# A change to a kernel

A Trainium2 kernel in raw Bass. Each change is traced through the code before it is run; then its result is given, and at the end why.

## The inputs

From the reference program:

~~~python
kernel_name = 'mk_flamingo_gated_d2_seqx_r4_91dbd7'
~~~

The reference program's inputs, by name, type and shape:

~~~text
x: float32 [2, 1024, 256]
ctx_1024: float32 [2, 77, 256]
g_xattn: float32 [2]
g_ffn: float32 [2]
L0_xattn_Wq: float32 [256, 256]
L0_xattn_bq: float32 [256]
L0_xattn_Wk: float32 [256, 256]
L0_xattn_bk: float32 [256]
L0_xattn_Wv: float32 [256, 256]
L0_xattn_bv: float32 [256]
L0_xattn_Wo: float32 [256, 256]
L0_xattn_bo: float32 [256]
L0_ffn_Wr: float32 [256, 8]
L0_ffn_br: float32 [8]
L0_ffn_W1: float32 [8, 256, 1024]
L0_ffn_b1: float32 [8, 1024]
L0_ffn_W2: float32 [8, 1024, 256]
L0_ffn_b2: float32 [8, 256]
L1_xattn_Wq: float32 [256, 256]
L1_xattn_bq: float32 [256]
L1_xattn_Wk: float32 [256, 256]
L1_xattn_bk: float32 [256]
L1_xattn_Wv: float32 [256, 256]
L1_xattn_bv: float32 [256]
L1_xattn_Wo: float32 [256, 256]
L1_xattn_bo: float32 [256]
L1_ffn_router_weight: float32 [8, 256]
L1_ffn_router_bias: float32 [8]
L1_ffn_gate_up_proj: float32 [8, 1024, 256]
L1_ffn_gate_up_proj_bias: float32 [8, 1024]
L1_ffn_down_proj: float32 [8, 256, 512]
L1_ffn_down_proj_bias: float32 [8, 256]
~~~

## The kernel

This version passes the check below. Parts that the changes do not touch are left out, as marked.

~~~python
from contextlib import ExitStack
import numpy as np
import concourse.bass as bass
from concourse import mybir
F32 = mybir.dt.float32
R32 = mybir.dt.float32r
I32 = mybir.dt.int32
U32 = mybir.dt.uint32
ALU = mybir.AluOpType
ACT = mybir.ActivationFunctionType
AX = mybir.AxisListType
P = 128
LAYERS = 2
B, SEQ, D = 2, 1024, 256
N = B * SEQ
NT = N // P
KD = D // P
H, DH, S = 16, 16, 77
HC = P // DH
SC = 512
FLAT = H * S
NCH = -(-FLAT // P)
# ... lines 23 to 25 left out
E = 8
TOPK = (2, 4)
# ... lines 28 to 30 left out
MT = tuple(N * k // P + E - 1 for k in TOPK)
IDLE = E - 1
SPARE = (E + IDLE) * P
ROW = D + E
# ... lines 35 to 38 left out
GROUPS = ((0, 4), (4, 8), (8, NCH))
def first_head(c):
    return c * P // S
def build_program(nc, a):
    with ExitStack() as ctx:
        def sb(name, shape, dt=F32):
            return ctx.enter_context(nc.sbuf_tensor(name, shape, dt))
        def sem(name):
            return ctx.enter_context(nc.semaphore(name))
# ... lines 48 to 54 left out
        ident = sb("ident", [P, P])
        tri = sb("tri", [P, P])
        ones = sb("ones", [P, P])
# ... lines 58 to 82 left out
        bo = sb("bo", [P, LAYERS, D])
        br = sb("br", [P, LAYERS, E])
# ... lines 85 to 92 left out
        xt = sb("xt", [P, 4, D])
        x2 = sb("x2", [P, 4, D + 4])
        rows = sb("rows", [P, 4, ROW])
        xn = sb("xn", [P, 2, D])
# ... lines 97 to 100 left out
        probs = sb("probs", [P, 2, NCH * P])
        probsT = sb("probsT", [P, NCH * P])
        top = sb("top", [P, H])
        rden = sb("rden", [P, H])
        ob = sb("ob", [P, D])
        oT = sb("oT", [P, D])
        xg = sb("xg", [P, 2, D])
        x2T = sb("x2T", [P, D])
        st1, mv1, rs1 = sb("st1", [P, 6]), sb("mv1", [P, 2]), sb("rs1", [P, 2])
        st2, mv2, rs2 = sb("st2", [P, 6]), sb("mv2", [P, 2]), sb("rs2", [P, 2])
        logits = sb("logits", [P, E])
# ... lines 112 to 117 left out
        mask = sb("mask", [P, 2, E])
        seen = sb("seen", [P, 2, E])
        slots = sb("slots", [P, E])
# ... lines 121 to 123 left out
        ysb = sb("ysb", [P, 2, 4, D])
# ... lines 125 to 142 left out
        sig_s = probsT[:, 0:512]
        GH = SC // 2
        hT_hi = sb("hT_hi", [P, WIDE], R32)
        hT_lo = sb("hT_lo", [P, WIDE], R32)
# ... lines 147 to 154 stand in the diff
            "p (a b) -> p a b", b=d)
        tab_f = row_of(1, 0, max(MT))
        tab = sb("tab", [1, TAB, max(MT)], I32)
# ... lines 158 to 168 left out
        ps = ctx.enter_context(nc.psum_tensor("ps", [P, 8, SC], F32))
        (params_loaded, wkv_loaded, consts_made, small_made, gates_ready, bo_scaled,
         wq_hi_done, wq_lo_done, kT_ready, kT_done, kT_hi_done, kT_lo_done, keys_done, v_ready,
         v_done, v_stored, v_flat, v_blocks_done) = [sem(n) for n in (
# ... lines 173 to 176 left out
        x_loaded = [sem(f"x_loaded{r}") for r in range(4)]
        (stats1, moments1, var1, rstd1, xn_done, xnT_ready, xT_hi_done, xT_lo_done, q_ready,
# ... lines 179 to 182 left out
         code_done, seen_done, count_ready, slots_done, slot_k_done, slot_f_done, slot_done) = [
            sem(n) for n in (
# ... lines 185 to 193 left out
        x2_stored = [sem(f"x2_stored{r}") for r in range(4)]
        scattered = [sem(f"scattered{r}") for r in range(4)]
        (total_ready, seen_zero, table_step, table_ready, zeros_stored, gates_passed) = [
            sem(n) for n in ("total_ready", "seen_zero", "table_step", "table_ready",
                             "zeros_stored", "gates_passed")]
        results_loaded = [sem(f"results_loaded{r}") for r in range(2)]
        (below_done, expw_done, rsum_done, share_done, added) = [sem(n) for n in (
            "below_done", "expw_done", "rsum_done", "share_done", "added")]
        out_stored = [sem(f"out_stored{r}") for r in range(4)]
# ... lines 203 to 209 stand in the diff
                "y_at_done", "mT_ready", "mT_hi_done", "mT_lo_done", "hid_ready", "hid_dve",
                "hid_act", "gate_done", "sig_done", "up_done", "glu_done", "glu_hid", "hT_ready",
                "hT_hi_done", "hT_lo_done", "y_ready", "y_done")]
        def need(eng, s, count):
            if isinstance(count, int) and count <= 0:
                return
            eng.wait_ge(s, count)
        def gate(eng, s, count):
            if isinstance(count, int) and count <= 0:
                return
# ... lines 220 to 239 stand in the diff
                return None
            return Tile(j, s - lag)
# ... lines 242 to 264 stand in the diff
        MBASE = [0, MT[0]]
        HBASE = [0, KH[0] // 4 * MT[0]]
# ... lines 267 to 273 left out
        SCORE_BANK, PT_BANK = 2, 5
# ... lines 275 to 281 left out
        def _(sp):
# ... lines 283 to 295 left out
            def values(l):
                whole = FLAT // P
                for b in range(B):
                    n = l * B + b
                    sp.wait_ge(v_done, n + 1)
                    sp.dma_start(flat_values[l, b].rearrange("h s d -> s h d"),
                                 vals[:, :, :]).then_inc(v_stored, 16)
                    sp.wait_ge(v_stored, 16 * (n + 1))
# ... lines 304 to 307 left out
                    sp.dma_start(flat_v[0:FLAT - whole * P, whole, :],
                                 src[whole * P:FLAT]).then_inc(v_flat, 16)
            def load_results(t, cl):
                K = TOPK[cl]
                gate(sp, added, adds(cl, t.at - 1) if cl or t.c > 1 or t.at is not t.c else 0)
                sp.dma_start(x2in[:, t.par, :], tile_of(attended[cl][bass.ds(t.at, 1)])
                             ).then_inc(results_loaded[t.par], 16)
                src = results[cl][SPARE:].rearrange("(k t p) d -> t p k d", k=K, p=P)
# ... lines 316 to 323 stand in the diff
                for e in range(E):
                    c = sp.value_load(cnt_i[0:1, e:e + 1], min_val=0, max_val=N)
                    sp.dma_start(dispatched[l][bass.ds(c + e * REGION, P), :],
# ... lines 327 to 334 stand in the diff
                    before = MBASE[l] if isinstance(t.at, int) and t.at < 4 \
                        else t.at + (MBASE[l] - 3)
                    gate(sp, mT_ready, before)
                    gate(sp, y_at_done, before)
# ... lines 339 to 342 left out
                loops = (MT[l] - 4) // 4
                with sp.Fori(0, loops) as j:
                    for u in range(4):
                        load(Tile(j, 4 + u))
                for t in range(4 + 4 * loops, MT[l]):
# ... lines 348 to 354 stand in the diff
                sp.dma_start(split_bias[part].rearrange("e n -> (e n)").rearrange(
                    "(p n) -> p n", p=P), t[:, :].bitcast(F32)).then_inc(bias_stored, 16)
            with sp.Fori(0, NT // 4 - 1) as j:
                for u in range(4):
                    t = Tile(j, 4 + u)
                    gate(sp, x2_done, t.at - 3)
                    sp.dma_start(xt[:, t.slot, :], tile_of(x_tiles[bass.ds(t.at, 1)])
                                 ).then_inc(x_loaded[t.slot], 16)
# ... lines 363 to 386 left out
            for r in range(4):
                sp.wait_ge(out_stored[r], 16 * (NT // 4))
        @block.gpsimd
        def _(pool):
# ... lines 391 to 396 left out
            def load_raw(e):
# ... lines 398 to 403 stand in the diff
                pool.tensor_scalar(w_hi[:, slot, :], raw[:, :], 1.0, 1.0, ALU.mult,
                                   ALU.mult).then_inc(hi_done, 1)
                gate(pool, hi_done, e + 1)
                pool.tensor_tensor(w_lo[:, slot, :], raw[:, :], w_hi[:, slot, :].bitcast(F32),
                                   ALU.subtract).then_inc(split_done, 1)
# ... lines 409 to 455 left out
            for k, s in enumerate(scattered + y_scattered):
                pool.dma_start(idle_part(k), idle_rows[:, :]).then_inc(s, HEAD_START)
            pool.wait_ge(params_loaded, 16 * 8)
            pool.tensor_scalar(b_hi[:, :], braw[:, :], 1.0, 1.0, ALU.mult,
                               ALU.mult).then_inc(bias_split, 1)
            pool.wait_ge(bias_split, 1)
            pool.tensor_tensor(b_lo[:, :], braw[:, :], b_hi[:, :].bitcast(F32),
# ... lines 463 to 491 stand in the diff
                        gate(pool, code_done, T + 1)
                        gate(pool, rows_done, T + 1)
                        for k in range(TOPK[l]):
                            pool.indirect_dma_start(
                                out=dispatched[l], out_offset=bass.IndirectOffsetOnAxis(
# ... lines 497 to 502 stand in the diff
                    if t := row_tile(l, j, s, 2):
                        G = t.at + MBASE[l]
                        gate(pool, y_at_done, G + 1)
# ... lines 506 to 514 stand in the diff
                            tab[0:1, n, bass.ds(t.at, 1)], min_val=lo, max_val=hi)
                        flags = [read(SPLIT0, 0, 1), read(SPLIT1, 0, 1)]
                        nxt = read(NEXT, 1, LAYERS * E - 1)
                        after = read(LOAD, 2, LAYERS * E - 1)
                        for slot in range(2):
                            with pool.If(flags[slot]):
                                split(slot, nxt)
                                gate(pool, split_done, nxt + 1)
# ... lines 523 to 533 stand in the diff
            pool.wait_ge(table_ready, 1)
# ... lines 535 to 541 left out
            pool.wait_ge(raw_loaded, 16 * (LAYERS * E + 1))
        @block.scalar
        def _(act):
            for r in range(4):
                act.sem_inc(x2_stored[r], HEAD_START)
            act.wait_ge(params_loaded, 16 * 8)
            act.activation(tgates[:, :], gates[:, :], ACT.Tanh).then_inc(gates_ready, 1)
            act.activation(wq_hi[:, :, :, :], wq[:, :, :, :], ACT.Copy).then_inc(wq_hi_done, 1)
# ... lines 550 to 553 left out
            def combine_weights(at, cl):
                C = at + NT * cl
                need(act, share_done, C)
                need(act, rsum_done, C)
                need(act, below_done, C + 1)
# ... lines 559 to 584 stand in the diff
                            act.activation(q_hi[:, c, :], ps[:, 1, c * P:(c + 1) * P],
# ... lines 586 to 606 stand in the diff
                        need(act, x2_done, T + 1)
                        need(act, best_kept, T + 1)
                        act.dma_start(tile_of(attended[l][bass.ds(Z.at, 1)]), x2[:, Z.slot, :]
                                      ).then_inc(x2_stored[Z.slot], 16)
                attention_steps(act, step)
            def experts(l):
                halves = KH[l] // 4
                def row_part(t):
                    need(act, hid_ready, (t.at + MBASE[l]) * 2)
                    need(act, mT_ready, t.at + MBASE[l] + 1)
                    act.activation(xT_hi[:, :], ps[:, 0, 0:D], ACT.Copy).then_inc(mT_hi_done, 1)
# ... lines 618 to 627 stand in the diff
                            need(act, hT_ready, h_t.at * halves + (HBASE[l] + h + 1))
                            act.activation(hT_hi[:, h * SC:(h + 1) * SC], ps[:, 3 + h, :],
                                           ACT.Copy).then_inc(hT_hi_done, 1)
                    if t and l == 0:
                        need(act, hT_ready, t.at * 2)
                        need(act, hid_ready, t.at * 2 + 2)
                        act.activation(hid[:, SC:WIDE], ps[:, 2, :], ACT.Relu
                                       ).then_inc(hid_act, 1)
                    if t and l == 1:
                        need(act, glu_hid, t.at * 2)
                        for h in range(2):
                            half = slice(h * GH, (h + 1) * GH)
                            need(act, gate_done, t.at * 2 + (h + 1))
                            act.activation(sig_s[:, half], gate_s[:, half], ACT.Sigmoid,
                                           scale=1.702).then_inc(sig_done, 1)
                    if n:
                        row_part(n)
# ... lines 645 to 653 left out
        def _(dve):
# ... lines 655 to 698 left out
            def combine(t, cl):
                K, C = TOPK[cl], t.at + NT * cl
# ... lines 701 to 711 left out
                for k in range(K):
                    if k:
                        dve.wait_ge(added, adds(cl, t.at) + k)
                    prev = xt[:, t.slot, :] if k else x2in[:, t.par, 0:D]
                    dve.scalar_tensor_tensor(
                        out=xt[:, t.slot, :], in0=ysb[:, t.par, k, :], scalar=share[:, k:k + 1],
                        in1=prev, op0=ALU.mult, op1=ALU.add).then_inc(added, 1)
            def attention(l):
                K = TOPK[l]
                def first_moments(A):
                    T = A.at + NT * l
                    if l == 0:
                        need(dve, x_loaded[A.slot], (A.quad + 1) * 16)
                    else:
                        combine(A, 0)
# ... lines 727 to 732 stand in the diff
                    a_cols, n_a = HPB * S, full * HPB
                    banks = ps[:, SCORE_BANK:SCORE_BANK + full, 0:a_cols].rearrange(
                        "p b (h s) -> p b h s", h=HPB)
                    last = ps[:, SCORE_BANK + full, 0:rest * S].rearrange(
                        "p (h s) -> p h s", h=rest)
                    top_a = top[:, 0:n_a].rearrange("p (b h) -> p b h", b=full)
                    need(dve, scores_ready, T + 1)
                    dve.tensor_reduce(top_a, banks, AX.X, ALU.max).then_inc(max_done, 1)
                    dve.tensor_reduce(top[:, n_a:H], last, AX.X, ALU.max).then_inc(max_done, 1)
                    need(dve, pT_ready, T * 3 - 3)
                    need(dve, max_done, T * 2 + 2)
                    dve.tensor_tensor(
                        probs[:, Q.par, 0:n_a * S].rearrange("p (b h s) -> p b h s", b=full,
                                                             h=HPB),
                        banks, over(top_a, 3, S), ALU.subtract
                    ).then_inc(shifted_part, 1)
                    dve.tensor_tensor(
                        probs[:, Q.par, n_a * S:FLAT].rearrange("p (h s) -> p h s", h=rest),
                        last, over(top[:, n_a:H], 2, S), ALU.subtract
                    ).then_inc(shifted, 1)
                def choose(R, Z):
# ... lines 754 to 765 stand in the diff
                        dve.max(best[:, :], logits[:, :]).then_inc(best_done, 1)
                        gate(dve, best_done, T + 1)
                        dve.max_index(best_at[:, :], best[:, :], logits[:, :]
# ... lines 769 to 792 left out
                    if R:
                        need(dve, chosen_done, T + 1)
                        dve.tensor_reduce(mask[:, R.par, :], chosen[:, R.slot, :, 0:K], AX.X,
                                          ALU.add).then_inc(mask_done, 1)
                        dve.tensor_tensor(
                            ranked[:, :, 0:K], chosen[:, R.slot, :, 0:K],
                            over(rank_rows[:, 0:K], 1, E),
                            ALU.mult).then_inc(ranked_done, 1)
# ... lines 801 to 805 left out
                    if R:
                        need(dve, mask_done, T + 1)
                        need(dve, seen_done, T)
                        dve.tensor_tensor(seen[:, 1 - R.par, :], seen[:, R.par, :],
                                          mask[:, R.par, :], ALU.add).then_inc(seen_done, 1)
                        need(dve, ranked_done, T + 1)
                        dve.tensor_reduce(ranks[:, :], ranked[:, :, 0:K], AX.X,
                                          ALU.add).then_inc(ranks_done, 1)
                        need(dve, ranks_done, T + 1)
                        dve.tensor_scalar(rows[:, R.slot, D:ROW], ranks[:, :],
# ... lines 816 to 822 stand in the diff
                        dve.tensor_tensor(xT_lo[:, :], ps[:, 0, 0:D], xT_hi[:, :].bitcast(F32),
# ... lines 824 to 829 stand in the diff
                            dve.scalar_tensor_tensor(
# ... lines 831 to 843 stand in the diff
                        need(dve, pv_ready, TF + 1)
                        dve.reciprocal(rden[:, :].rearrange("p (h o) -> p h o", o=1),
                                       out[:, :, DH:DV]).then_inc(rden_done, 1)
                        need(dve, oT_ready, TF)
                        need(dve, rden_done, TF + 1)
                        dve.tensor_tensor(ob[:, :].rearrange("p (h d) -> p h d", h=H),
# ... lines 850 to 859 stand in the diff
                            out=x2[:, F.slot, 0:D], in0=ps[:, 7, 0:D], scalar=tgates[:, l:l + 1],
                            in1=xg[:, F.par, :], op0=ALU.mult, op1=ALU.add
                        ).then_inc(x2_done, 1)
# ... lines 863 to 876 stand in the diff
            steps = [0]
            def table(l):
                M = MT[l]
# ... lines 880 to 930 left out
            def experts(l):
# ... lines 932 to 935 left out
                def row_part(t, place):
                    G = t.at + MBASE[l]
# ... lines 938 to 947 stand in the diff
                    place = place_of(n) if n else None
                    if h_t:
                        for h in range(halves):
                            need(dve, hT_hi_done, h_t.at * halves + (HBASE[l] + h + 1))
                            dve.tensor_tensor(
                                hT_lo[:, h * SC:(h + 1) * SC], ps[:, 3 + h, :],
                                hT_hi[:, h * SC:(h + 1) * SC].bitcast(F32), ALU.subtract
                            ).then_inc(hT_lo_done, 1)
                    if t and l == 0:
                        need(dve, hT_ready, t.at * 2)
                        need(dve, hid_ready, t.at * 2 + 1)
                        dve.tensor_scalar(hid[:, 0:SC], ps[:, 1, :], 0.0, None, ALU.max
                                          ).then_inc(hid_dve, 1)
                    if t and l == 1:
                        for h in range(2):
                            T = t.at * 2 + h
                            half = slice(h * GH, (h + 1) * GH)
                            need(dve, hid_ready, T + (MBASE[1] * 2 + 1))
                            dve.tensor_scalar(gate_s[:, half], ps[:, 1 + h, 0:GH], 7.0, None,
                                              ALU.min).then_inc(gate_done, 1)
                            dve.tensor_scalar(up_s[:, half], ps[:, 1 + h, GH:2 * GH], 7.0, -7.0,
                                              ALU.min, ALU.max).then_inc(up_done, 1)
                            need(dve, sig_done, T + 1)
                            dve.tensor_tensor(gate_s[:, half], gate_s[:, half],
                                              sig_s[:, half], ALU.mult).then_inc(glu_done, 1)
                            if h == 0:
                                need(dve, hT_ready, t.at + HBASE[1])
                            need(dve, glu_done, T + 1)
                            dve.scalar_tensor_tensor(
                                out=hid[:, half], in0=up_s[:, half], scalar=1.0,
                                in1=gate_s[:, half], op0=ALU.add, op1=ALU.mult
                            ).then_inc(glu_hid, 1)
                    if n:
                        row_part(n, place)
# ... lines 982 to 1000 left out
        def _(pe):
            def keys_values(l):
# ... lines 1003 to 1007 left out
                for b in range(B):
                    for c in range(KD):
                        n = (l * B + b) * KD + c
                        need(pe, kT_done, n - 1)
                        for k in range(KD):
                            mm = pe.matmul(ps[:, n % 2, 0:S], wkv[:, l, 0, k, c * P:(c + 1) * P],
# ... lines 1014 to 1016 left out
                    for k in range(KD):
                        mm = pe.matmul(ps[0:S, 2, 0:D], ctxT[:, b, k, :], wkv[:, l, 1, k, :],
# ... lines 1019 to 1023 left out
            def transposed(bank, src, ready):
                for c in range(KD):
                    mm = pe.transpose(ps[:, bank, c * P:(c + 1) * P],
                                      src[:, c * P:(c + 1) * P], ident[:, :])
                mm.then_inc(ready, 1)
            def split_product(out, terms, start=True, stop=True):
                for n, (l_hi, l_lo, r_hi, r_lo) in enumerate(terms):
                    for m, (lhs, rhs) in enumerate(((l_hi, r_hi), (l_hi, r_lo), (l_lo, r_hi))):
                        mm = pe.matmul(out, lhs, rhs, start=start and n == 0 and m == 0,
                                       stop=stop and n == len(terms) - 1 and m == 2)
                return mm
            def attention(l):
                def scores(Q):
                    T = Q.at + NT * l
                    batch = Q.at // (NT // B)
                    need(pe, shifted, T)
                    need(pe, q_lo_done, T * 2 + 2)
                    for c, h, n in pieces:
                        at = (h - c * HC) * S
                        keys = [key[:, bass.ds(batch, 1), c, at:at + n * S].rearrange(
                            "p a n -> p (a n)") for key in (key_hi, key_lo)]
                        mm = split_product(
# ... lines 1046 to 1070 stand in the diff
                                (wq_hi[:, l, k, c * P:(c + 1) * P],
                                 wq_lo[:, l, k, c * P:(c + 1) * P],
                                 xT_hi[:, k * P:(k + 1) * P], xT_lo[:, k * P:(k + 1) * P])
# ... lines 1074 to 1083 stand in the diff
                                    ps[:, 7, at:at + SPAN * DV], probsT[:, c * P:(c + 1) * P],
                                    v_blocks[:, bass.ds(batch, 1), c, :].rearrange(
# ... lines 1086 to 1101 stand in the diff
                                           wo[:, l, k, :], start=k == 0, stop=k == KD - 1)
# ... lines 1103 to 1119 stand in the diff
                pe.wait_ge(slots_done, NT * (l + 1))
                pe.wait_ge(seen_done, NT * (l + 1))
                pe.matmul(ps[:, 0, 0:E], ones[:, :], seen[:, 0, :], start=True,
                          stop=True).then_inc(total_ready, 1)
            def experts(l):
                def row_part(t):
                    G = t.at + MBASE[l]
                    need(pe, mT_lo_done, G)
                    pe.wait_ge(rows_loaded[t.slot], (t.quad + (uses(l, t.slot) + 1)) * 16)
# ... lines 1129 to 1133 left out
                def first_product(t, slot, expert):
                    T = t.at
                    pe.wait_ge(split_done, expert + (l * E + 1))
                    pe.wait_ge(bias_loaded, (expert + (l * E + 1)) * 16)
# ... lines 1138 to 1163 left out
                def hidden_transposes(t):
                    halves = KH[l] // 4
                    need(pe, hT_lo_done, t.at * halves + HBASE[l])
                    for h in range(halves):
                        if l == 0:
                            need(pe, (hid_dve, hid_act)[h], t.at + 1)
                        for c in range(4):
                            if l == 1 and c % 2 == 0:
                                need(pe, glu_hid, t.at * 2 + (c // 2 + 1))
                            mm = pe.transpose(ps[:, 3 + h, c * P:(c + 1) * P],
# ... lines 1174 to 1176 left out
                def step(j, s):
                    t, n, h_t, y_t = [row_tile(l, j, s, lag) for lag in (0, -1, 1, 2)]
                    slot = look_up(t, SLOT, 1) if t else None
                    expert = look_up(t, EXPERT, E - 1) if t else None
                    y_slot = look_up(y_t, SLOT, 1) if y_t else None
                    if y_t:
                        second_product(y_t, y_slot)
                    if h_t:
                        hidden_transposes(h_t)
                    if t:
                        first_product(t, slot, expert)
                    if n:
                        row_part(n)
# ... lines 1190 to 1245 left out
~~~

## The check

Each version is built for the chip and then run in the instruction-level simulator with its race detector on. The run must end, and the outputs must be finite and agree with the reference within bounds. A version can fail by a data race, a semaphore race, a deadlock, NaN or inf, wrong values, a read of memory that it has not written, or a refusal by the build. The simulator fills memory that was never written with NaN and refuses most reads of bytes that still belong to an earlier tile.

## Change 1, to the kernel above

~~~diff
--- before.py
+++ after.py
@@ -147,8 +147,8 @@
         xm = sb("xm", [P, 4, ROW])
         wq = xm[:, :, :].rearrange("p a b -> p (a b)")[:, 0:LAYERS * KD * D].rearrange(
             "p (l k n) -> p l k n", l=LAYERS, k=KD)
-        y = ysb[:, 0]
-        y_at = sb("y_at", [P, 4], U32)
+        y = ysb[:, :].rearrange("p a b c -> p (a b) c")
+        y_at = sb("y_at", [P, 8], U32)
         TAB = 8
         ROWAT, EXPERT, SLOT, SPLIT0, SPLIT1, NEXT, LOAD, PLACE = range(TAB)
         row_of = lambda n, c0, d: probs[0:1, n, c0:c0 + E * max(MT)].rearrange(
@@ -203,7 +203,7 @@
         raw_loaded, hi_done, split_done, bias_split, bias_stored, bias_loaded = [sem(n) for n in (
             "raw_loaded", "hi_done", "split_done", "bias_split", "bias_stored", "bias_loaded")]
         rows_loaded = [sem(f"rows_loaded{r}") for r in range(4)]
-        y_scattered = [sem(f"y_scattered{r}") for r in range(4)]
+        y_scattered = [sem(f"y_scattered{r}") for r in range(8)]
         (y_at_done, mT_ready, mT_hi_done, mT_lo_done, hid_ready, hid_dve, hid_act, gate_done,
          sig_done, up_done, glu_done, glu_hid, hT_ready, hT_hi_done, hT_lo_done, y_ready, y_done) = [
             sem(n) for n in (
@@ -220,20 +220,23 @@
             eng.wait_ge(s, count)
             eng.sem_inc(gates_passed, 1)
         class Tile:
-            def __init__(self, j, const):
+            def __init__(self, j, const, unroll=4):
                 self.c = const
                 self.slot = const % 4
-                self.at = const if j is None else j * 4 + const
+                self.slot8 = const % 8
                 self.par = const % 2
-                self.quad = const // 4 if j is None else j + const // 4
-                self.pair = const // 2 if j is None else j * 2 + const // 2
+                self.at, self.pair, self.quad, self.oct = [
+                    const // n if j is None else j * (unroll // n) + const // n
+                    for n in (1, 2, 4, 8)]
+        LAGS = 6
+        LOOPS = (NT - LAGS) // 4
         def attention_steps(eng, step):
-            for s in range(4):
+            for s in range(LAGS):
                 step(None, s)
-            with eng.Fori(0, NT // 4 - 1) as j:
+            with eng.Fori(0, LOOPS) as j:
                 for u in range(4):
-                    step(j, 4 + u)
-            for s in range(NT, NT + 4):
+                    step(j, LAGS + u)
+            for s in range(LAGS + 4 * LOOPS, NT + LAGS):
                 step(None, s)
         def stage(j, s, lag):
             if j is None and not 0 <= s - lag < NT:
@@ -242,23 +245,25 @@
         def expert_steps(eng, l, step):
             for s in range(3):
                 step(None, s)
-            loops = (MT[l] - 4) // 4
+            loops = (MT[l] - 4) // 8
             with eng.Fori(0, loops) as j:
-                for u in range(4):
+                for u in range(8):
                     step(j, 3 + u)
-            for s in range(4 * loops + 3, MT[l] + 2):
+            for s in range(8 * loops + 3, MT[l] + 2):
                 step(None, s)
         def row_tile(l, j, s, lag):
             if j is None and not 0 <= s - lag < MT[l]:
                 return None
-            return Tile(j, s - lag)
+            return Tile(j, s - lag, 8)
         def scatter_count(l, r, quad):
             return quad * (16 * TOPK[l]) + (l * (16 * TOPK[0] * (NT // 4)) + HEAD_START)
         def idle_part(k):
             at = E * REGION + k % IDLE * P
             return dispatched[k // IDLE][at:at + P, :]
-        def uses(l, r):
-            return sum(len(range(r, MT[x], 4)) for x in range(l))
+        def uses(l, r, ring=4):
+            return sum(len(range(r, MT[x], ring)) for x in range(l))
+        def y_count(l, t):
+            return t.oct * 16 + (uses(l, t.slot8, 8) * 16 + HEAD_START)
         def adds(cl, at):
             return at * TOPK[cl] + cl * NT * TOPK[0]
         HEAD_START = 16
@@ -316,8 +321,9 @@
                 sp.dma_start(ysb[:, t.par, 0:K, :], src[bass.ds(t.at, 1)].rearrange(
                     "a p k d -> (a p) k d")).then_inc(results_loaded[t.par], 16)
             def results_there(l):
+                for r in range(8):
+                    sp.wait_ge(y_scattered[r], 16 * uses(l + 1, r, 8) + HEAD_START)
                 for r in range(4):
-                    sp.wait_ge(y_scattered[r], 16 * uses(l + 1, r) + HEAD_START)
                     sp.wait_ge(x2_stored[r], 16 * (l + 1) * (NT // 4) + HEAD_START)
             def experts(l):
                 sp.wait_ge(table_ready, l + 1)
@@ -327,8 +333,9 @@
                                  zero_rows[:, :]).then_inc(zeros_stored, 16)
                 for r in range(4):
                     sp.wait_ge(scattered[r], scatter_count(l, r, NT // 4))
-                    sp.wait_ge(y_scattered[r], uses(l, r) * 16 + HEAD_START)
-                sp.wait_ge(zeros_stored, 16 * (LAYERS * IDLE - 8 + E * (l + 1)))
+                for r in range(8):
+                    sp.wait_ge(y_scattered[r], uses(l, r, 8) * 16 + HEAD_START)
+                sp.wait_ge(zeros_stored, 16 * (LAYERS * IDLE - 12 + E * (l + 1)))
                 def load(t):
                     at = sp.value_load(tab[0:1, ROWAT, bass.ds(t.at, 1)], min_val=0,
                                        max_val=E * REGION + (IDLE - 1) * P)
@@ -348,7 +355,7 @@
                     load(Tile(None, t))
             values(0)
             sp.wait_ge(consts_made, 1)
-            for k in range(8, LAYERS * IDLE):
+            for k in range(12, LAYERS * IDLE):
                 sp.dma_start(idle_part(k), idle_rows[:, :]).then_inc(zeros_stored, 16)
             for part, t in enumerate((b_hi, b_lo)):
                 sp.wait_ge(bias_split, part + 1)
@@ -398,6 +405,7 @@
                 pool.dma_start(raw[:, :], tile_of(a["weights"][bass.ds(e, 1)])
                                ).then_inc(raw_loaded, 16)
             def split(slot, e):
+                gate(pool, bias_loaded, e * 16)
                 pool.dma_start(w_bias[:, slot, :].bitcast(F32), split_bias[:, bass.ds(e, 1), :]
                                .rearrange("h a n -> h (a n)")).then_inc(bias_loaded, 16)
                 gate(pool, raw_loaded, (e + 1) * 16)
@@ -463,29 +471,18 @@
                                ALU.subtract).then_inc(bias_split, 1)
             pool.wait_ge(bo_scaled, LAYERS)
             def attention(l):
-                def moments(A, T, mom, mv, rs, var, rstd, norm):
-                    need(pool, norm, T)
+                def normalise(out, rows_in, T, mom, mv, rs, var, rstd, norm):
                     need(pool, mom, T + 1)
                     pool.tensor_tensor(rs[:, 0:1], mv[:, 1:2], eps_col[:, :],
                                        ALU.add).then_inc(var, 1)
                     need(pool, var, T + 1)
                     pool.tensor_tensor(rs[:, 1:2], rs[:, 0:1], minus_half[:, :],
                                        ALU.pow).then_inc(rstd, 1)
+                    gate(pool, rstd, T + 1)
+                    pool.tensor_scalar(out, rows_in, mv[:, 0:1], rs[:, 1:2], ALU.subtract,
+                                       ALU.mult).then_inc(norm, 1)
                 def step(j, s):
-                    A, Q, F, _, Z = [stage(j, s, lag) for lag in range(5)]
-                    if A:
-                        moments(A, A.at + NT * l, moments1, mv1, rs1, var1, rstd1, xn_done)
-                    if Q:
-                        T = Q.at + NT * l
-                        if l == 0:
-                            need(pool, x_loaded[Q.slot], (Q.quad + 1) * 16)
-                        else:
-                            need(pool, added, adds(0, Q.at + 1))
-                        need(pool, x2_done, T - 1)
-                        pool.tensor_tensor(xg[:, Q.par, :], xt[:, Q.slot, :], bo[:, l, :],
-                                           ALU.add).then_inc(xg_done, 1)
-                    if F:
-                        moments(F, F.at + NT * l, moments2, mv2, rs2, var2, rstd2, rows_done)
+                    A, _, S2, F, _, _, Z = [stage(j, s, lag) for lag in range(LAGS + 1)]
                     if Z:
                         T = Z.at + NT * l
                         gate(pool, slot_done, T + 1)
@@ -497,6 +494,24 @@
                                     ap=slot_at[:, Z.slot, k:k + 1], axis=0),
                                 in_=rows[:, Z.slot, :], in_offset=None
                             ).then_inc(scattered[Z.slot], 16)
+                    if S2:
+                        T = S2.at + NT * l
+                        if l == 0:
+                            need(pool, x_loaded[S2.slot], (S2.quad + 1) * 16)
+                        else:
+                            need(pool, added, adds(0, S2.at + 1))
+                        need(pool, x2_done, T - 1)
+                        pool.tensor_tensor(xg[:, S2.par, :], xt[:, S2.slot, :], bo[:, l, :],
+                                           ALU.add).then_inc(xg_done, 1)
+                    if A:
+                        T = A.at + NT * l
+                        gate(pool, xnT_ready, T - 1)
+                        normalise(xn[:, A.par, :], xt[:, A.slot, :], T, moments1, mv1, rs1, var1,
+                                  rstd1, xn_done)
+                    if F:
+                        gate(pool, scattered[F.slot], scatter_count(l, F.slot, F.quad))
+                        normalise(rows[:, F.slot, 0:D], x2[:, F.slot, 0:D], F.at + NT * l,
+                                  moments2, mv2, rs2, var2, rstd2, rows_done)
                 attention_steps(pool, step)
             def experts(l):
                 def step(j, s):
@@ -506,9 +521,9 @@
                         gate(pool, y_done, G + 1)
                         pool.indirect_dma_start(
                             out=results[l], out_offset=bass.IndirectOffsetOnAxis(
-                                ap=y_at[:, t.slot:t.slot + 1], axis=0),
-                            in_=y[:, t.slot, :], in_offset=None
-                        ).then_inc(y_scattered[t.slot], 16)
+                                ap=y_at[:, t.slot8:t.slot8 + 1], axis=0),
+                            in_=y[:, t.slot8, :], in_offset=None
+                        ).then_inc(y_scattered[t.slot8], 16)
                     t = row_tile(l, j, s, 1)
                     if t and not (j is None and t.c == 0):
                         read = lambda n, lo, hi: pool.value_load(
@@ -523,11 +538,11 @@
                                 load_raw(after)
                                 pool.nop()
                 expert_steps(pool, l, step)
+            attention(0)
             pool.wait_ge(bias_stored, 32)
             split(0, 0)
             pool.wait_ge(split_done, 1)
             load_raw(1)
-            attention(0)
             split(1, 1)
             pool.wait_ge(split_done, 2)
             load_raw(2)
@@ -559,26 +574,28 @@
                 act.activation(expw[:, 0:TOPK[cl]], below[:, 0:TOPK[cl]], ACT.Exp,
                                accum_out=wsum[:, :]).then_inc(expw_done, 1)
             def attention(l):
+                def copy_probs(n, TF):
+                    c0, c1 = GROUPS[n]
+                    need(act, pT_ready, TF * 3 + (n + 1))
+                    act.activation(probsT[:, c0 * P:c1 * P],
+                                   ps[:, PT_BANK + n % 2, 0:(c1 - c0) * P],
+                                   ACT.Copy).then_inc(pT_copied, 1)
                 def step(j, s):
-                    A, Q, F, R, Z = [stage(j, s, lag) for lag in range(5)]
+                    A, Q, S2, F, R, _, Z = [stage(j, s, lag) for lag in range(LAGS + 1)]
                     if Q:
                         T = Q.at + NT * l
                         need(act, q_ready, T)
                         need(act, xnT_ready, T + 1)
                         act.activation(xT_hi[:, :], ps[:, 0, 0:D], ACT.Copy
                                        ).then_inc(xT_hi_done, 1)
+                    if F:
+                        TF = F.at + NT * l
+                        need(act, pv_ready, TF)
+                        for n in range(2):
+                            copy_probs(n, TF)
                     if A and l:
                         combine_weights(A.at, 0)
-                    if F:
-                        T = F.at + NT * l
-                        need(act, pv_ready, T)
-                        for n, (c0, c1) in enumerate(GROUPS):
-                            need(act, pT_ready, T * 3 + n + 1)
-                            act.activation(probsT[:, c0 * P:c1 * P],
-                                           ps[:, PT_BANK + n % 2, 0:(c1 - c0) * P],
-                                           ACT.Copy).then_inc(pT_copied, 1)
                     if Q:
-                        T = Q.at + NT * l
                         need(act, scores_ready, T)
                         need(act, q_ready, T + 1)
                         for c in range(KD):
@@ -586,21 +603,22 @@
                                            ACT.Identity, bias=bq[:, l, c:c + 1]
                                            ).then_inc(q_hi_done, 1)
                     if F:
-                        T = F.at + NT * l
-                        need(act, proj_ready, T)
-                        need(act, oT_ready, T + 1)
-                        act.activation(oT[:, :], ps[:, 1, 0:D], ACT.Copy).then_inc(oT_copied, 1)
+                        copy_probs(2, TF)
                     if R:
-                        T = R.at + NT * l
-                        need(act, logits_ready, T)
-                        need(act, x2T_ready, T + 1)
+                        TR = R.at + NT * l
+                        need(act, logits_ready, TR)
+                        need(act, x2T_ready, TR + 1)
                         act.activation(x2T[:, :], ps[:, 0, 0:D], ACT.Copy
                                        ).then_inc(x2T_copied, 1)
-                    if Q:
-                        T = Q.at + NT * l
+                    if F:
+                        need(act, proj_ready, TF)
+                        need(act, oT_ready, TF + 1)
+                        act.activation(oT[:, :], ps[:, 1, 0:D], ACT.Copy).then_inc(oT_copied, 1)
+                    if S2:
+                        T = S2.at + NT * l
                         need(act, shifted, T + 1)
-                        act.activation(probs[:, Q.par, 0:FLAT], probs[:, Q.par, 0:FLAT], ACT.Exp,
-                                       scale=(DH ** -0.5 if l == 0 else 1.0)
+                        act.activation(probs[:, S2.par, 0:FLAT], probs[:, S2.par, 0:FLAT],
+                                       ACT.Exp, scale=(DH ** -0.5 if l == 0 else 1.0)
                                        ).then_inc(exp_done, 1)
                     if Z:
                         T = Z.at + NT * l
@@ -618,10 +636,9 @@
                 def step(j, s):
                     t, n, h_t, y_t = [row_tile(l, j, s, lag) for lag in (0, -1, 1, 2)]
                     if y_t:
-                        need(act, y_scattered[y_t.slot],
-                             y_t.quad * 16 + (uses(l, y_t.slot) * 16 + HEAD_START))
+                        need(act, y_scattered[y_t.slot8], y_count(l, y_t))
                         need(act, y_ready, y_t.at + (MBASE[l] + 1))
-                        act.activation(y[:, y_t.slot, :], ps[:, 5, 0:D], ACT.Copy
+                        act.activation(y[:, y_t.slot8, :], ps[:, 5, 0:D], ACT.Copy
                                        ).then_inc(y_done, 1)
                     if h_t:
                         for h in range(halves):
@@ -727,6 +744,7 @@
                         need(dve, added, adds(0, A.at + 1))
                     dve.bn_stats(st1[:, :], xt[:, A.slot, :]).then_inc(stats1, 1)
                     gate(dve, stats1, T + 1)
+                    gate(dve, xn_done, T)
                     dve.bn_aggr(mv1[:, :], st1[:, :]).then_inc(moments1, 1)
                 def softmax_shift(Q):
                     T = Q.at + NT * l
@@ -754,12 +772,12 @@
                     if R:
                         T = R.at + NT * l
                         need(dve, logits_ready, T + 1)
-                        dve.tensor_tensor(logits[:, :], ps[:, 0, D:D + E], br[:, l, :],
+                        dve.tensor_tensor(logits[:, :], ps[:, 1, D:D + E], br[:, l, :],
                                           ALU.add).then_inc(logits_done, 1)
                     if Z:
                         TZ = Z.at + NT * l
                         need(dve, count_ready, TZ + 1)
-                        dve.tensor_tensor(slots[:, :], ps[:, 0, D + E:D + 2 * E],
+                        dve.tensor_tensor(slots[:, :], ps[:, 1, D + E:D + 2 * E],
                                           region_base[:, :], ALU.add).then_inc(slots_done, 1)
                     if R:
                         gate(dve, logits_done, T + 1)
@@ -816,7 +834,8 @@
                                           token_ids[:, bass.ds(R.at, 1)], None, ALU.add
                                           ).then_inc(code_done, 1)
                 def step(j, s):
-                    A, Q, F, R, Z = [stage(j, s, lag) for lag in range(5)]
+                    A, Q, S2, F, _, C, Z = [stage(j, s, lag) for lag in range(LAGS + 1)]
+                    choose(C, Z)
                     if Q:
                         T = Q.at + NT * l
                         need(dve, xT_hi_done, T + 1)
@@ -824,6 +843,8 @@
                                           ALU.subtract).then_inc(xT_lo_done, 1)
                     if A:
                         first_moments(A)
+                    if S2:
+                        softmax_shift(S2)
                     if Q:
                         need(dve, q_hi_done, T * 2 + 2)
                         for c in range(KD):
@@ -831,13 +852,6 @@
                                 out=q_lo[:, c, :], in0=ps[:, 1, c * P:(c + 1) * P],
                                 scalar=bq[:, l, c:c + 1], in1=q_hi[:, c, :].bitcast(F32),
                                 op0=ALU.add, op1=ALU.subtract).then_inc(q_lo_done, 1)
-                    if A:
-                        TA = A.at + NT * l
-                        need(dve, xnT_ready, TA - 1)
-                        need(dve, rstd1, TA + 1)
-                        dve.tensor_scalar(xn[:, A.par, :], xt[:, A.slot, :], mv1[:, 0:1],
-                                          rs1[:, 1:2], ALU.subtract, ALU.mult
-                                          ).then_inc(xn_done, 1)
                     if F:
                         TF = F.at + NT * l
                         out = ps[:, 7, 0:H * DV].rearrange("p (h d) -> p h d", h=H)
@@ -850,10 +864,8 @@
                                           out[:, :, 0:DH],
                                           over(rden[:, :], 2, DH),
                                           ALU.mult).then_inc(o_done, 1)
-                    if Q:
-                        softmax_shift(Q)
-                    if F:
-                        need(dve, x2_stored[F.slot], F.quad * 16 + (l * (NT // 4) * 16 + HEAD_START))
+                        need(dve, x2_stored[F.slot],
+                             F.quad * 16 + (l * (NT // 4) * 16 + HEAD_START))
                         need(dve, xg_done, TF + 1)
                         need(dve, proj_ready, TF + 1)
                         dve.scalar_tensor_tensor(
@@ -863,14 +875,8 @@
                         need(dve, x2_done, TF + 1)
                         dve.bn_stats(st2[:, :], x2[:, F.slot, 0:D]).then_inc(stats2, 1)
                         gate(dve, stats2, TF + 1)
+                        gate(dve, rows_done, TF)
                         dve.bn_aggr(mv2[:, :], st2[:, :]).then_inc(moments2, 1)
-                    choose(R, Z)
-                    if F:
-                        need(dve, scattered[F.slot], scatter_count(l, F.slot, F.quad))
-                        need(dve, rstd2, TF + 1)
-                        dve.tensor_scalar(rows[:, F.slot, 0:D], x2[:, F.slot, 0:D], mv2[:, 0:1],
-                                          rs2[:, 1:2], ALU.subtract, ALU.mult
-                                          ).then_inc(rows_done, 1)
                 dve.memset(seen[:, 0, :], 0.0).then_inc(seen_zero, 1)
                 dve.wait_ge(seen_zero, l + 1)
                 attention_steps(dve, step)
@@ -938,10 +944,9 @@
                     need(dve, mT_hi_done, G + 1)
                     dve.tensor_tensor(xT_lo[:, :], ps[:, 0, 0:D], xT_hi[:, :].bitcast(F32),
                                       ALU.subtract).then_inc(mT_lo_done, 1)
-                    gate(dve, y_scattered[t.slot],
-                         t.quad * 16 + (uses(l, t.slot) * 16 + HEAD_START))
+                    gate(dve, y_scattered[t.slot8], y_count(l, t))
                     gate(dve, rows_loaded[t.slot], (t.quad + (uses(l, t.slot) + 1)) * 16)
-                    dve.tensor_copy(y_at[:, t.slot:t.slot + 1],
+                    dve.tensor_copy(y_at[:, t.slot8:t.slot8 + 1],
                                     xm[:, t.slot, bass.ds(place + D, 1)]).then_inc(y_at_done, 1)
                 def step(j, s):
                     t, n, h_t = [row_tile(l, j, s, lag) for lag in (0, -1, 1)]
@@ -1046,25 +1051,28 @@
                             ps[:, SCORE_BANK + h // HPB, h % HPB * S:(h % HPB + n) * S],
                             [(q_hi[:, c, :], q_lo[:, c, :], *keys)])
                     mm.then_inc(scores_ready, 1)
+                def transpose_probs(F, n):
+                    c0, c1 = GROUPS[n]
+                    need(pe, pT_copied, (F.at + NT * l) * 3 + (1 if n == 2 else 0))
+                    for c in range(c0, c1):
+                        mm = pe.transpose(ps[:, PT_BANK + n % 2, (c - c0) * P:(c - c0 + 1) * P],
+                                          probs[:, F.par, c * P:(c + 1) * P], ident[:, :])
+                    mm.then_inc(pT_ready, 1)
                 def step(j, s):
-                    _, Q, F, R, Z = [stage(j, s, lag) for lag in range(5)]
+                    _, Q, S2, F, R, C, _ = [stage(j, s, lag) for lag in range(LAGS + 1)]
+                    if S2:
+                        scores(S2)
                     if Q:
                         T = Q.at + NT * l
-                        need(pe, best_done, T - 2)
                         need(pe, xn_done, T + 1)
                         transposed(0, xn[:, Q.par, :], xnT_ready)
                     if F:
                         TF = F.at + NT * l
                         need(pe, exp_done, TF + 1)
-                        for n, (c0, c1) in enumerate(GROUPS):
-                            need(pe, pT_copied, TF * 3 + (1 if n == 2 else 0))
-                            for c in range(c0, c1):
-                                mm = pe.transpose(
-                                    ps[:, PT_BANK + n % 2, (c - c0) * P:(c - c0 + 1) * P],
-                                    probs[:, F.par, c * P:(c + 1) * P], ident[:, :])
-                            mm.then_inc(pT_ready, 1)
+                        transpose_probs(F, 0)
+                        transpose_probs(F, 1)
                     if Q:
-                        need(pe, oT_copied, T - 1)
+                        need(pe, best_done, T - 3)
                         need(pe, xT_lo_done, T + 1)
                         for c in range(KD):
                             mm = split_product(ps[:, 1, c * P:(c + 1) * P], [
@@ -1074,10 +1082,11 @@
                                 for k in range(KD)])
                         mm.then_inc(q_ready, 1)
                     if F:
+                        transpose_probs(F, 2)
                         need(pe, x2_done, TF)
                         batch = F.at // (NT // B)
                         for n, (c0, c1) in enumerate(GROUPS):
-                            need(pe, pT_copied, TF * 3 + n + 1)
+                            need(pe, pT_copied, TF * 3 + (n + 1))
                             for c in range(c0, c1):
                                 at = first_head(c) * DV
                                 mm = pe.matmul(
@@ -1086,16 +1095,15 @@
                                         "p a n -> p (a n)"),
                                     start=c == 0, stop=c == NCH - 1, skip_group_check=True)
                         mm.then_inc(pv_ready, 1)
-                    if Q:
-                        scores(Q)
-                    if F:
-                        need(pe, o_done, TF + 1)
-                        transposed(1, ob, oT_ready)
                     if R:
                         TR = R.at + NT * l
                         need(pe, rows_done, TR + 1)
                         transposed(0, rows[:, R.slot, :], x2T_ready)
                     if F:
+                        if Q:
+                            need(pe, q_lo_done, T * 2 + 2)
+                        need(pe, o_done, TF + 1)
+                        transposed(1, ob, oT_ready)
                         need(pe, oT_copied, TF + 1)
                         for k in range(KD):
                             mm = pe.matmul(ps[:, 7, 0:D], oT[:, k * P:(k + 1) * P],
@@ -1103,17 +1111,16 @@
                         mm.then_inc(proj_ready, 1)
                     if R:
                         need(pe, x2T_copied, TR + 1)
-                    if Z:
-                        TZ = Z.at + NT * l
-                        need(pe, mask_done, TZ + 1)
-                        pe.matmul(ps[:, 0, D + E:D + 2 * E], tri[:, :], mask[:, Z.par, :],
+                    if C:
+                        TC = C.at + NT * l
+                        need(pe, mask_done, TC + 1)
+                        pe.matmul(ps[:, 1, D + E:D + 2 * E], tri[:, :], mask[:, C.par, :],
                                   start=True, stop=False)
-                        mm = pe.matmul(ps[:, 0, D + E:D + 2 * E], ones[:, :],
-                                       seen[:, Z.par, :], start=False, stop=True)
-                        mm.then_inc(count_ready, 1)
+                        pe.matmul(ps[:, 1, D + E:D + 2 * E], ones[:, :], seen[:, C.par, :],
+                                  start=False, stop=True).then_inc(count_ready, 1)
                     if R:
                         for k in range(KD):
-                            mm = pe.matmul(ps[:, 0, D:D + E], x2T[:, k * P:(k + 1) * P],
+                            mm = pe.matmul(ps[:, 1, D:D + E], x2T[:, k * P:(k + 1) * P],
                                            wr[:, l, k, :], start=k == 0, stop=k == KD - 1)
                         mm.then_inc(logits_ready, 1)
                 attention_steps(pe, step)
~~~

### Trace

1. Hunks in order.
   - `y` becomes all of `ysb` (8 slots) and `y_at` 8 columns; `y_scattered` has 8 semaphores.
   - `Tile` gains `slot8`, `oct` and `unroll`.
   - Attention gets `LAGS = 6`; the expert loop is unrolled by 8; `uses` takes a ring, and `y_count` is new.
   - SP waits for 8 `y_scattered` and stores idle parts 12 and 13.
   - `split` gates on `bias_loaded`; `attention(0)` moves ahead of the first split.
   - Pool now writes `xn` and `rows[:, F.slot, 0:D]`; DVE loses these two writes and the `scattered[F.slot]` wait.
   - ACT, DVE and PE steps are reordered over A, Q, S2, F, R, C, Z at lags 0 to 6.
   - Logits and counts move from bank 0 to bank 1.

2. Trip counts. NT = 16, so `LOOPS` = 10//4 = 2. Steps 0..5, the loop 6..13, the tail 14..21. At the last step Z = 15. In the loop the constant of A is at most 9, plus 4 makes 13, so no tile leaves 0..15, and Z at s=6 is tile 0. Experts: MT = 39 and 71, loops 4 and 8. The bodies cover 3..34 and 3..66, the tails 35..40 and 67..72, where y_t is 38 and 70. The look-ahead inside the loops reaches 35 and 67, both in range. `quad` is j*2 + c//4 and `oct` is j + c//8, both right for stride 8.

3. The y ring. Tile t uses slot t%8, and `y_count` at layer 0 is oct*16+16. Tile 8 waits for 32, which is the head start plus tile 0's scatter. For layer 1, slot 7 has `uses` = 4 (7, 15, 23, 31) and slots 0..6 have 5, total 39. ACT waits on it before `y`, DVE before `y_at`. Does ysb[:,1] meet `load_results`? `results_there` waits for all eight semaphores at `uses(l+1, r, 8)`. The printed reader in `combine` finishes before layer 1's experts through attention. Lines 125 to 142 could name other views of `ysb`; they are not shown.

4. Idle parts. `scattered + y_scattered` is 12 entries, k 0..11; SP does 12 and 13, and 14-12 = 2 agrees with the new `zeros_stored` wait.

5. The split. `gate(pool, bias_loaded, e*16)` waits for every earlier bias DMA, so two DMAs cannot be in flight together on that count. With e = 0 it is skipped. Moving the first split later only delays `split_done`, for which PE waits in `first_product`. Attention 0 prints no wait on it.

6. Pool's normalise. Does dropping `need(pool, norm, T)` expose `rs1`? DVE runs `gate(dve, xn_done, T)` before `bn_aggr`, and Pool waits on `moments1` T+1, so the previous read of `rs1` and `mv1` is over. `gate(dve, rows_done, TF)` does the same for `mv2` and `rs2`. Is `st1` overwritten while the previous aggregate reads it? In step s DVE first waits on `xT_hi_done` for tile s-1, which follows `xnT_ready`, `xn_done` and `moments1` of that tile. For `st2`, `proj_ready` follows PE's transpose of `rows` for R = F-1, hence `moments2` of F-1. Within Pool, var and rstd are waited on. The operands are fp32 SBUF, legal for GpSimd, which touches no PSUM here.

7. The rows ring. Tile F is written in Pool step F+3 after `scattered[F.slot]`. The scatter of F-4 was issued in Pool step F+2, so the wait can be met, and it asks for the full count (K DMAs of 16 each per tile). DVE's code columns lost their direct wait; `logits_ready` follows x2T, `rows_done` and Pool's gate, which orders them. `slot_at` for tile T is written in step T+6, after DVE's own wait on `scattered[Z.slot]` in `choose`.

8. The x2, xt and xg rings. x2 tile F waits for the store of F-4, issued by ACT in step F+2, before F+3. SP loads xt tile t after `x2_done` t-3, that is tile t-4 in DVE step t-1, ahead of use at step t. xg tile s-2 needs `x2_done` of tile s-4, reached in DVE step s-1.

9. Bank 1, the riskiest place. In step s PE writes q, oT, the count for C = s-5, then logits for R = s-4. The count matmul that raises `count_ready` is followed by the logits matmul in the same bank, with no wait between. Can DVE read the count during that matmul? `choose(C, Z)` of step s+1 first waits `logits_ready` for tile s-4, the last PE write of step s. At s = 20 PE has C = 15 and no R, so no logits follow the count and the Z-only read at 21 is alone.

10. Next PE write of bank 1: q in step s+1 waits `best_done` T-3 with T = s, which covers tile s-4. In `choose`, the logits read and the slots read are issued before `dve.max`. The Trainium skill calls the VectorE queue strict FIFO, and says the next op does not start until the pipe empties, so both PSUM reads lie before it. For T = 0..3 there is no earlier logits tile in layer 0; in layer 1 the counts are long met.

11. oT after q: `q_lo_done` T*2+2, and `q_lo` follows both `q_hi`. At s = 17 and 18 Q is absent; `scores(S2)` at 17 already waits `q_lo_done` of tile 15, and `o_done` of this step follows DVE's `choose` of this step. Count after oT: `oT_copied`. At s = 19 and 20 F is absent, and `mask_done` follows the earlier reads. A start flag on logits clears the bits of the bank, but the count pair is already complete.

12. Bank 0: the R transpose follows `xT_lo_done` of this step, and the next Q transpose follows `x2T_copied`. At s = 17 onward R alone uses it. Banks 2 to 4 wait on `shifted`; banks 5 and 6 on `pT_copied` (3TF, then 3TF+1); bank 7 on `x2_done` and `o_done`.

13. Deadlock, step s. PE: scores (q_lo of step s-1), Q transpose (xn from Pool step s-1), probs 0 and 1 (exp of step s-1), q, probs 2, pv, R, oT, proj, count, logits. ACT: xT_hi, copies 0 and 1, `combine_weights` in layer 1, q_hi, copy 2, x2T, oT, exp, the `attended` store. DVE: choose (PE step s-1), xT_lo, A, shift, q_lo, o, x2. PE's q needs xT_lo, ahead of DVE's first wait on q_hi. x2T precedes oT on both PE and ACT. Pool's S2 needs DVE step s-1, its A needs DVE's early part of step s, and its F comes last. No cycle appears.

14. `mask` and `seen`. The count for C = T reads seen[T.par]. DVE overwrites that entry in choose(T+1), after `count_ready` for Z = T. mask[par] is next written by T+2, later still.

15. Weighing. The riskiest access is the logits and count pair sharing bank 1 with q and oT; `need(pe, best_done, T - 3)` and DVE's wait on `logits_ready` before the count close it. What remains is unseen: views of `ysb`, and the semaphore and register totals. The forecast is a pass.

Verdict before the run: it passes the check (chance of passing: 77 in 100).

### Result

The version passed the check.

## Why change 1 passed

A near version failed with a semaphore race:

~~~text
SemaphoreRace: PE (I-11983) waits for semaphore $202 bias_loaded >= 16, which can be met by Pool (I-1669) (incremented it to 16) and also by Pool (I-1678) (incremented it to 32): on hardware the wait may pass after either.
~~~

From that version to this one:

~~~diff
--- before.py
+++ after.py
@@ -406,4 +406,5 @@
                                ).then_inc(raw_loaded, 16)
             def split(slot, e):
+                gate(pool, bias_loaded, e * 16)
                 pool.dma_start(w_bias[:, slot, :].bitcast(F32), split_bias[:, bass.ds(e, 1), :]
                                .rearrange("h a n -> h (a n)")).then_inc(bias_loaded, 16)
~~~

The near version broke at `bias_loaded`, which every `split` raises by 16. The change moves `attention(0)` ahead of `split(0, 0)`, so `split(1, 1)` now follows with only `pool.wait_ge(split_done, 1)` and `load_raw(1)` between. `split_done` comes from Pool's `tensor_tensor` into `w_lo`; it says nothing about the `w_bias` DMA. Two bias DMAs could therefore be in flight on one semaphore.

PE waits in `first_product` with `(expert + (l * E + 1)) * 16`, which is 16 for expert 0 of layer 0. The near version lacks `gate(pool, bias_loaded, e * 16)`, and its message says that PE's wait for 16 can be met by I-1669 (to 16) or I-1678 (to 32). These are likely the DMAs of `split(0, 0)` and `split(1, 1)`.

With the line, `split(1, 1)` waits for 16 before it issues its DMA, so the raise to 32 comes after the first DMA has landed. For e = 0 `gate` returns at once.

The message gives the checker's rule. The Trainium skill's DMA page gives the chip's: with two DMAs in flight on one semaphore, the later one's early engine completions can fill the count before the earlier has landed.

In the earlier kernel `attention(0)` stood between the two splits; that version passed, but no printed Pool wait in it names `bias_loaded`, so what supplied the order there is not shown.

The trace in hindsight. The forecast was right. Step 5 decided it: the gate "waits for every earlier bias DMA", which is the protection that the near run shows to be needed.

Step 5 is false in "only delays `split_done`": the move also takes `attention(0)` out from between `split(0, 0)` and `split(1, 1)`, leaving just the `split_done` wait and `load_raw(1)`.

Step 10 is false in "the next op does not start until the pipe empties" as a general rule: the Trainium skill's VectorE page adds that a next op that is not held starts earlier.

Step 15 named another place as riskiest; no near run tests it. The pass settles the open doubts of steps 3 and 15 about `ysb` views and semaphore totals for the simulator and the build only.

To carry over. When a move brings together two DMAs that raise the same semaphore, and some wait counts only the first, check that the second is issued only once the first is known to have landed, for example after a wait, on any engine, for the first's full count; a wait on a neighbouring compute semaphore does not by itself give that.
